# Rotary cross-attention, output projection with residual, and ternary-weight feed-forward block

A Trainium2 kernel in raw Bass, and a series of changes to it. Each change is traced through the code, then its result is given.

The kernel runs five stages in turn: `project`, `attend`, `ternarise`, `mix` and `ffn`, each a block with one program per engine that it uses and semaphores between them. `run_steps` emits a program as some peeled steps, a loop whose body holds four steps, and a peeled tail; `at.back(d)` lets a program work on the tile or group of d steps earlier. In `attend`, 32 groups of four heads pass through a first score product for the row maxima, a second product with the maximum folded in through two extra stack rows, `exponentials`, and `weigh_v`. Score tiles rotate over PSUM banks 4 to 6 under `exp_done`, the first product uses two halves `score_slot` under `scores_ready` and `scores_read`, and bank 7 holds the weighted sums under `pv_done` and `o_saved`. Buffers of two or four slots are reused after counted waits that cover their last reader.

## The inputs

The reference program's inputs, by name, type and shape:

~~~text
x: float32 [4, 512, 512]
ctx_1024: float32 [4, 512, 256]
fside_BxSx2_0: float32 [4, 512, 2]
L0_xattn_Wq: float32 [512, 512]
L0_xattn_Wkv: float32 [256, 1024]
L0_xattn_Wout: float32 [512, 512]
L0_xattn_bout: float32 [512]
L0_ffn_w_fc: float32 [2048, 512]
L0_ffn_w_proj: float32 [512, 2048]
~~~

## The kernel

This version passes the check below. Parts that the changes do not touch are left out, as marked.

~~~python
import math
from contextlib import ExitStack
import concourse.bass as bass
from concourse import mybir
F32 = mybir.dt.float32
BF16 = mybir.dt.bfloat16
F16 = mybir.dt.float16
ACT = mybir.ActivationFunctionType
ALU = mybir.AluOpType
AX = mybir.AxisListType
P = 128
BATCH, SEQ, DIM, CTX = 4, 512, 512, 256
HEADS, HEAD = 32, 16
FFN = 4 * DIM
ROWS = BATCH * SEQ
TILES = ROWS // P
CHUNKS = SEQ // P
KX, KC = DIM // P, CTX // P
KF = FFN // P
GH = 4
HG = HEADS // GH
GROUPS = BATCH * HG
GW = GH * HEAD
PARTS = 3
STACK = 6 * HEAD
AXES, FREQS = 2, 4
ANGLES = AXES * FREQS
LN_EPS, FFN_EPS = 1e-5, 1e-6
Q_B = 128.0
ROUNDER = 1.5 * 2.0 ** 23
TWO_PI_HIGH = 6.28125
TWO_PI_LOW = 2 * math.pi - TWO_PI_HIGH
PI_BELOW = 3.1415925
TURN = 4
class At:
# ... lines 36 to 40 left out
    def back(self, by):
        return At(self.turn, self.k - by)
    def within(self, count):
        return self.looped or 0 <= self.k < count
# ... lines 45 to 47 left out
    def slot(self, m):
        return self.k % m
def run_steps(eng, count, later, head, step):
    for s in range(head):
        step(At(0, s))
    turns = (count - head) // TURN
    with eng.Fori(0, turns) as turn:
        for u in range(TURN):
            step(At(turn, head + u))
    for s in range(head + turns * TURN, count + later):
        step(At(0, s))
def need(eng, semaphore, value):
    if not isinstance(value, int) or value > 0:
        eng.wait_ge(semaphore, value)
def need_apart(eng, semaphore, value, over):
    if not isinstance(value, int) or value > 0:
        eng.wait_ge(semaphore, value).then_inc(over, 1)
def allocators(nc, stack, stage):
    def sb(name, shape, dt):
        return stack.enter_context(nc.sbuf_tensor(f"{stage}_{name}", shape, dt))
    def pb(name, shape, dt):
        return stack.enter_context(nc.psum_tensor(f"{stage}_{name}", shape, dt))
    def sem(name):
        return stack.enter_context(nc.semaphore(f"{stage}_{name}"))
    return sb, pb, sem
def project(nc, x, ctx, pos, wq, wkv, ident, v_all, q_parts, k_parts):
    with ExitStack() as stack:
# ... lines 75 to 126 left out
        PAIR_STORES = 16 * 2 * 2 * PARTS
        START = 1
        waited = sem("waited")
        block = stack.enter_context(nc.Block())
        @block.sync
        def _(sp):
# ... lines 133 to 147 left out
            def store(at):
                pair = at.slot(4) // 2
                for s, where in ((0, k_parts), (1, q_parts)):
# ... lines 151 to 153 left out
                    for part in range(PARTS):
                        for g in range(2):
                            sp.dma_start(view[at.quad, g, part, :, :, pair * 2 * P:(pair + 1) * 2 * P],
                                         parts[g * GW:(g + 1) * GW, pair, s, part]).then_inc(parts_stored[pair], 16)
            def step(at):
                if at.within(TILES) and not (isinstance(at.n, int) and at.n == 0):
                    load_ctx(at)
                    load_x(at)
                if at.back(6).within(TILES) and at.back(6).slot(2) == 1:
                    store(at.back(6))
            run_steps(sp, TILES, 6, 8, step)
            for pair in range(2):
                sp.wait_ge(parts_stored[pair], PAIR_STORES * BATCH + START)
        @block.tensor
        def _(pe):
            def turn_inputs(at):
                r = at.slot(2)
                pe.wait_ge(ctx_loaded[at.slot(TURN)], at.quad * 16 + 16)
                need(pe, ctxT_saved, at.n)
                for k in range(KC):
                    mm = nc.tensor.transpose(ctxT_bank[:, k * P:(k + 1) * P],
                                             ctx_sb[:, at.slot(TURN), k * P:(k + 1) * P], ident[:])
                mm.then_inc(ctx_turned, 1)
                pe.wait_ge(xn_ready, at.n + 1)
                need(pe, xT_saved, at.n)
                for k in range(KX):
                    mm = nc.tensor.transpose(xT_bank[:, k * P:(k + 1) * P], xn[:, r, k * P:(k + 1) * P], ident[:])
                mm.then_inc(x_turned, 1)
            def product(out, lhs, rhs, blocks, done):
                for k in range(blocks):
                    mm = nc.tensor.matmul(out, lhs[:, k * P:(k + 1) * P], rhs[:, k, :],
                                          start=(k == 0), stop=(k == blocks - 1))
                mm.then_inc(done, 1)
            def project_kv(at):
                r = at.slot(2)
# ... lines 189 to 197 left out
            def turn_rotated(at):
                for s in range(2):
                    pe.wait_ge(summed[s], at.n + 1)
                    need(pe, rest_done[s], at.n)
                    for k in range(KX):
                        mm = nc.tensor.transpose(turned_bank[s][:, k * P:(k + 1) * P],
                                                 rotated[s][:, k * P:(k + 1) * P], ident[:])
                    mm.then_inc(turned[s], 1)
            pe.wait_ge(w_ordered, 2)
            pe.wait_ge(w_loaded["wv"], 16)
            def step(at):
                if at.back(2).within(TILES):
                    turn_inputs(at.back(2))
                if at.back(3).within(TILES):
                    project_kv(at.back(3))
                if at.back(4).within(TILES):
                    turn_rotated(at.back(4))
                if at.back(3).within(TILES):
                    project_q(at.back(3))
            run_steps(pe, TILES, 4, 5, step)
        @block.vector
        def _(dve):
            def make_tables():
                flat = angle[:].rearrange("p t a f -> p (t a f)")
                done = [0]
                def then(ins, more=1):
# ... lines 224 to 252 left out
            def statistics(at):
                r = at.slot(2)
                dve.wait_ge(x_loaded[at.slot(TURN)], at.quad * 16 + 16)
                dve.bn_stats(stats[:, r], x_sb[:, at.slot(TURN)]).then_inc(stats_done, 1)
                need_apart(dve, stats_done, at.n + 1, waited)
                need_apart(dve, xn_ready, at.n - 1, waited)
                dve.bn_aggr(moments[:, r], stats[:, r]).then_inc(stats_ready, 1)
            def normalise(at):
# ... lines 261 to 285 left out
            def part_now(at, s, part):
                half = at.slot(2)
                return parts[:, at.slot(4) // 2, s, part, :, half * P:(half + 1) * P]
# ... lines 289 to 291 left out
            def step(at):
                if at.within(TILES) and not (isinstance(at.n, int) and at.n == 0):
                    statistics(at)
                if at.back(1).within(TILES):
                    normalise(at.back(1))
                if at.back(3).within(TILES):
                    rope_products(at.back(3), 0)
                if at.back(4).within(TILES):
                    take_first(at.back(4), 0)
                    take_first(at.back(4), 1)
                if at.back(3).within(TILES):
                    rope_products(at.back(3), 1)
            run_steps(dve, TILES, 4, 5, step)
        @block.scalar
        def _(act):
            def part_now(at, s, part):
                half = at.slot(2)
                return parts[:, at.slot(4) // 2, s, part, :, half * P:(half + 1) * P]
            def order_weights():
                order = lambda t, k: t.rearrange("p k (g h d) -> p (k g) d h", h=GH, d=HEAD)
                plain = lambda t: t.rearrange("p k (g d h) -> p (k g) d h", h=GH, d=HEAD)
                act.wait_ge(w_loaded["wk"], 16)
                nc.scalar.copy(plain(wk_sb[:]), order(wk_raw[:], KC)).then_inc(w_ordered, 1)
                act.wait_ge(w_loaded["wq"], 16)
                nc.scalar.copy(plain(wq_sb[:]), order(w_raw[:], KX)).then_inc(w_ordered, 1)
            def save_inputs(at):
                r = at.slot(2)
                act.wait_ge(ctx_turned, at.n + 1)
                need(act, v_projected, at.n - 1)
                nc.scalar.copy(ctxT[:, r], ctxT_bank).then_inc(ctxT_saved, 1)
                act.wait_ge(x_turned, at.n + 1)
                need(act, projected[1], at.n - 1)
                nc.scalar.copy(xT[:, r], xT_bank).then_inc(xT_saved, 1)
            def save_v(at):
                need_apart(act, v_projected, at.n + 1, waited)
                out = v_all[:].rearrange("p (b g) c e -> p b c g e", b=BATCH)[:, at.quad, at.slot(CHUNKS)]
                nc.scalar.copy(out, v_bank.rearrange("p (g e) -> p g e", g=HG)).then_inc(v_saved, 1)
            def first_two(at, s):
                pair = at.slot(4) // 2
                need(act, parts_stored[pair], at.quad * PAIR_STORES + START)
                act.wait_ge(turned[s], at.n + 1)
                nc.scalar.copy(part_now(at, s, 0), turned_bank[s].rearrange("p (k c) -> p k c", k=KX)
                               ).then_inc(first_done[s], 1)
                act.wait_ge(rest_done[s], at.n + 1)
                nc.scalar.copy(part_now(at, s, 1), rest[s][:].rearrange("p (k c) -> p k c", k=KX)
                               ).then_inc(second_done[s], 1)
            order_weights()
# ... lines 339 to 344 left out
            def step(at):
                if at.back(2).within(TILES):
                    save_inputs(at.back(2))
                if at.back(4).within(TILES):
                    first_two(at.back(4), 0)
                if at.back(3).within(TILES):
                    save_v(at.back(3))
                if at.back(4).within(TILES):
                    first_two(at.back(4), 1)
            run_steps(act, TILES, 4, 5, step)
        @block.gpsimd
        def _(pool):
            def spread(at):
                r = at.slot(2)
                need_apart(pool, stats_ready, at.n + 1, waited)
                need_apart(pool, xn_ready, at.n - 1, waited)
                pool.tensor_scalar(rstd[:, r, 0:1], moments[:, r, 1:2], LN_EPS, None, ALU.add).then_inc(power_ready, 1)
                pool.wait_ge(power_ready, at.n + 2)
# ... lines 363 to 376 left out
            def step(at):
                if at.within(TILES):
                    spread(at)
                if at.back(3).within(TILES):
                    sum_products(at.back(3), 0)
                if at.back(4).within(TILES):
                    last_part(at.back(4), 0)
                    last_part(at.back(4), 1)
                if at.back(3).within(TILES):
                    sum_products(at.back(3), 1)
            run_steps(pool, TILES, 4, 5, step)
def attend(nc, ident16, v_all, q_parts, k_parts, o_all):
    with ExitStack() as stack:
# ... lines 390 to 395 left out
        neg_max = sb("neg_max", [P, 2, GH * CHUNKS], F32)
        max_parts = sb("max_parts", [P, 2, 2 * GH * CHUNKS], BF16)
        max_rows = sb("max_rows", [2 * GH * CHUNKS, 2, P], BF16)
        banks = pb("banks", [P, 8, SEQ], F32)
        score_slot = [banks[:, 0:2], banks[:, 2:4]]
        PV_BANK = banks[:, 7]
        ST_BANK = [4 + k % 3 for k in range(15)] + [5]
        ST_BEFORE = [max(j for j in range(k - 16, k) if ST_BANK[j % 16] == ST_BANK[k]) for k in range(16)]
        STACK_LOADS = 16 * 7
        stacks_loaded = [sem(f"stacks_loaded_{i}") for i in range(TURN)]
        max_loaded = [sem(f"max_loaded_{i}") for i in range(TURN)]
        ones_ready, v_staged = sem("ones_ready"), sem("v_staged")
        scores_ready, scores_read = sem("scores_ready"), sem("scores_read")
        neg_ready, high_ready, split_ready = sem("neg_ready"), sem("high_ready"), sem("split_ready")
        st_ready, exp_done = sem("st_ready"), sem("exp_done")
        pv_done, o_saved = sem("pv_done"), sem("o_saved")
        def score_use(at, j):
            if at.looped or at.n > 0:
                return at.n * 9 - 1 + j + (j >= 3)
            return j
        def turn_use(at):
            return at.n * 9 + 11 - (3 if not at.looped and at.n == GROUPS - 1 else 0)
        waited = sem("waited")
        block = stack.enter_context(nc.Block())
        @block.sync
        def _(sp):
            def load_stacks(at):
                slot = at.slot(TURN)
                need(sp, st_ready, (at.n - TURN + 1) * 16)
                for stack_sb, where, runs in (
                    (q_stack, q_parts, ((0, 0, 3), (3, 0, 2), (5, 0, 1))),
                    (k_stack, k_parts, ((0, 1, 1), (1, 0, 1), (2, 0, 1), (3, 0, 3))),
                ):
                    src = where[at.n].rearrange("t (d h) c -> (t d) (h c)", h=GH)
                    for to, part, count in runs:
                        sp.dma_start(
                            stack_sb[to * HEAD:(to + count) * HEAD, slot].rearrange("p h c -> p (h c)"),
                            src[part * HEAD:(part + count) * HEAD],
                        ).then_inc(stacks_loaded[slot], 16)
            def load_max(at):
                sp.wait_ge(scores_read, turn_use(at) + 1)
                sp.dma_start(
                    q_stack[STACK:STACK + 2, at.slot(TURN)].rearrange("p h (c q) -> p (h c) q", c=CHUNKS),
                    max_rows[:, at.slot(2)],
                ).then_inc(max_loaded[at.slot(TURN)], 16)
            def step(at):
                if at.within(GROUPS):
                    load_stacks(at)
                if at.back(2).within(GROUPS):
                    load_max(at.back(2))
            run_steps(sp, GROUPS, 3, 4, step)
        @block.tensor
        def _(pe):
            def scores(at, j):
                head, slot = j // 2, at.slot(TURN)
                if j == 0:
                    pe.wait_ge(stacks_loaded[slot], at.quad * STACK_LOADS + STACK_LOADS)
                need(pe, scores_read, score_use(at, j) - (2 if j == 3 and (at.looped or at.n > 0) else 1))
                for i in range(2):
                    c = j % 2 * 2 + i
                    mm = nc.tensor.matmul(score_slot[j % 2][:, i],
                                          q_stack[0:STACK, slot, head, c * P:(c + 1) * P],
                                          k_stack[0:STACK, slot, head, :], start=True, stop=True)
                mm.then_inc(scores_ready, 1)
            def turn_max(at):
                pe.wait_ge(split_ready, at.n + 1)
                need(pe, scores_read, turn_use(at))
                out = score_slot[0][0:2 * GH * CHUNKS, 0, 0:P // 2].bitcast(BF16)
                nc.tensor.transpose(out, max_parts[:, at.slot(2)], ident16[:]).then_inc(scores_ready, 1)
            def scores_turned(at, k):
                c, head, slot = k // GH, k % GH, at.slot(TURN)
                if k == 0:
                    pe.wait_ge(max_loaded[slot], at.quad * 16 + 16)
                need(pe, exp_done, at.n * 16 + ST_BEFORE[k] + 1)
                nc.tensor.matmul(banks[:, ST_BANK[k]], k_stack[0:STACK + 2, slot, head, c * P:(c + 1) * P],
                                 q_stack[0:STACK + 2, slot, head, :], start=True, stop=True).then_inc(st_ready, 1)
            def weigh_v(at, c):
                pe.wait_ge(exp_done, at.n * 16 + GH * (c + 1))
                if c == 0:
                    pe.wait_ge(v_staged, at.n + 1)
                    need(pe, o_saved, at.n)
                for j in range(GH):
                    mm = nc.tensor.matmul(PV_BANK[32 * j:32 * j + 32], v_ones[:, at.slot(2), c, j, :],
                                          probs[:, c, j, :], start=(c == 0), stop=(c == CHUNKS - 1))
                mm.then_inc(pv_done, 1)
            pe.wait_ge(ones_ready, 2)
            def step(at):
                turned, before = at.back(2), at.back(3)
                for c in range(CHUNKS):
                    if turned.within(GROUPS):
                        scores_turned(turned, 4 * c)
                        scores_turned(turned, 4 * c + 1)
                    if at.within(GROUPS):
                        scores(at, 2 * c)
                    if c == 0 and before.within(GROUPS):
                        weigh_v(before, CHUNKS - 1)
                    if c > 0 and turned.within(GROUPS):
                        weigh_v(turned, c - 1)
                    if turned.within(GROUPS):
                        scores_turned(turned, 4 * c + 2)
                        scores_turned(turned, 4 * c + 3)
                    if c == 1 and at.back(1).within(GROUPS):
                        turn_max(at.back(1))
                    if at.within(GROUPS):
                        scores(at, 2 * c + 1)
            run_steps(pe, GROUPS, 3, 4, step)
        @block.vector
        def _(dve):
            def row_maxima(at, j):
                dve.wait_ge(scores_ready, score_use(at, j) + 1)
                if j == 0:
                    need(dve, split_ready, at.n - 1)
                dve.tensor_reduce(maxima[:, at.slot(2), 2 * j:2 * j + 2], score_slot[j % 2],
                                  AX.X, ALU.max).then_inc(scores_read, 1)
            def save_turned(at):
                dve.wait_ge(scores_ready, turn_use(at) + 1)
                last = at.back(2)
                if last.looped or last.n >= 0:
                    dve.wait_ge(max_loaded[last.slot(TURN)], last.quad * 16 + 16)
                dve.tensor_copy(max_rows[:, at.slot(2)],
                                score_slot[0][0:2 * GH * CHUNKS, 0, 0:P // 2].bitcast(BF16)
                                ).then_inc(scores_read, 1)
            dve.memset(v_ones[:], 1.0).then_inc(ones_ready, 1)
            dve.memset(k_stack[STACK:STACK + 2], 1.0).then_inc(ones_ready, 1)
            def step(at):
                for j in range(2 * GH):
                    if j == 3 and at.back(1).within(GROUPS):
                        save_turned(at.back(1))
                    if at.within(GROUPS):
                        row_maxima(at, j)
            run_steps(dve, GROUPS, 2, 4, step)
        @block.scalar
        def _(act):
            def exponentials(at, k):
                c, head = k // GH, k % GH
                act.wait_ge(st_ready, at.n * 16 + k + 1)
                if head == 0:
                    need(act, pv_done, (at.n - 1) * CHUNKS + c + 1)
                nc.scalar.activation(probs[:, c, head, :], banks[:, ST_BANK[k]], ACT.Exp,
                                     scale=1 / math.sqrt(HEAD)).then_inc(exp_done, 1)
            def save_sums(at):
                need_apart(act, pv_done, (at.n + 1) * CHUNKS, waited)
                nc.scalar.copy(o_all[:, at.n], PV_BANK).then_inc(o_saved, 1)
            def step(at):
                for k in range(16):
                    if at.back(2).within(GROUPS):
                        exponentials(at.back(2), k)
                    if k == 3 and at.back(3).within(GROUPS):
                        save_sums(at.back(3))
            run_steps(act, GROUPS, 3, 4, step)
        @block.gpsimd
        def _(pool):
            def stage_v(at):
                need(pool, pv_done, (at.n - 1) * CHUNKS)
                pool.tensor_copy(v_ones[:, at.slot(2), :, :, 0:HEAD],
                                 v_all[:, at.n].rearrange("p c (h d) -> p c h d", h=GH)).then_inc(v_staged, 1)
            def split_maxima(at):
                r, half = at.slot(2), GH * CHUNKS
                need_apart(pool, scores_read, score_use(at, 7) + 1, waited)
                pool.tensor_scalar(neg_max[:, r], maxima[:, r], -1.0, None, ALU.mult).then_inc(neg_ready, 1)
                need_apart(pool, neg_ready, at.n + 1, waited)
                if at.looped or at.n >= 2:
                    need_apart(pool, scores_ready, turn_use(at.back(2)) + 1, waited)
                pool.tensor_scalar(max_parts[:, r, 0:half], neg_max[:, r], 1.0, None, ALU.mult
                                   ).then_inc(high_ready, 1)
                pool.wait_ge(high_ready, at.n + 1)
                pool.tensor_tensor(max_parts[:, r, half:2 * half], neg_max[:, r], max_parts[:, r, 0:half],
                                   ALU.subtract).then_inc(split_ready, 1)
            pool.wait_ge(ones_ready, 1)
            def step(at):
                if at.back(1).within(GROUPS):
                    stage_v(at.back(1))
                if at.within(GROUPS):
                    split_maxima(at)
            run_steps(pool, GROUPS, 2, 4, step)
def ternarise(nc, w_fc, w_proj, ident16, fcT, projT, gammas):
    with ExitStack() as stack:
        sb, pb, sem = allocators(nc, stack, "ternarise")
        WIDTH = FFN * DIM // P
# ... lines 575 to 587 left out
        PIECES = WIDTH // FFN
        waited = sem("waited")
        block = stack.enter_context(nc.Block())
        @block.sync
        def _(sp):
            sp.dma_start(raw[0][:].rearrange("p (o d) -> p o d", d=DIM),
                         w_fc.rearrange("(o p) d -> p o d", p=P)).then_inc(loaded[0], 16)
            sp.dma_start(raw[1][:].rearrange("p (o d) -> p o d", d=FFN),
                         w_proj.rearrange("(o p) d -> p o d", p=P)).then_inc(loaded[1], 16)
        @block.vector
        def _(dve):
            dve.memset(ones[:], 1.0).then_inc(ones_ready, 1)
            for w in range(2):
                dve.wait_ge(loaded[w], 16)
                dve.tensor_reduce(sums[:, w:w + 1], raw[w][:], AX.X, ALU.add,
                                  apply_absolute_value=True).then_inc(summed, 1)
            for w in range(2):
                dve.wait_ge(total_ready, w + 1)
                dve.tensor_scalar(gammas[:, w:w + 1], banks[:, w, 0:1], 1.0 / (FFN * DIM), None, ALU.mult
                                  ).then_inc(gamma_ready, 1)
                dve.wait_ge(gamma_ready, 3 * w + 1)
                dve.tensor_scalar(gamma_eps[:, w:w + 1], gammas[:, w:w + 1], FFN_EPS, None, ALU.add
                                  ).then_inc(gamma_ready, 1)
                dve.wait_ge(gamma_ready, 3 * w + 2)
                dve.tensor_scalar(limit[:, w, 0:1], gamma_eps[:, w:w + 1], 0.5, None, ALU.mult)
                dve.tensor_scalar(limit[:, w, 1:2], gamma_eps[:, w:w + 1], -0.5, None, ALU.mult
                                  ).then_inc(gamma_ready, 1)
                dve.wait_ge(gamma_ready, 3 * w + 3)
                for i in range(PIECES):
                    n, piece = w * PIECES + i, slice(i * FFN, (i + 1) * FFN)
                    need(dve, ternary_ready, n - 1)
                    dve.tensor_scalar(below[:, n % 2], raw[w][:, piece], limit[:, w, 1:2], None, ALU.is_lt
                                      ).then_inc(cut, 1)
                    dve.wait_ge(cut, n + 1)
                    dve.scalar_tensor_tensor(ternary[w][:, piece], raw[w][:, piece], limit[:, w, 0:1],
                                             below[:, n % 2], ALU.is_gt, ALU.subtract).then_inc(ternary_ready, 1)
        @block.tensor
        def _(pe):
            pe.wait_ge(ones_ready, 1)
            for w in range(2):
                pe.wait_ge(summed, w + 1)
                nc.tensor.matmul(banks[:, w, 0:1], ones[:], sums[:, w:w + 1], start=True, stop=True
                                 ).then_inc(total_ready, 1)
            for n in range(2 * PIECES * 2):
                pe.wait_ge(ternary_ready, n // 2 + 1)
                need(pe, saved, n - 1)
                out = banks[:, 2 + n % 2].bitcast(F16)
                w, first = n // (2 * PIECES), n % (2 * PIECES) * 8
                for i in range(8):
                    mm = nc.tensor.transpose(out[:, i * P:(i + 1) * P],
                                             ternary[w][:, (first + i) * P:(first + i + 1) * P], ident16[:])
                mm.then_inc(turned, 1)
        @block.scalar
        def _(act):
            for n in range(4 * PIECES):
                act.wait_ge(turned, n + 1)
                src = banks[:, 2 + n % 2].bitcast(F16)
                m = n % (2 * PIECES)
                if n < 2 * PIECES:
                    out = fcT[:].rearrange("p k (o q) -> p o k q", q=P)[:, 2 * m:2 * m + 2]
                    src = src.rearrange("p (o k q) -> p o k q", o=2, k=KX)
                    for o in range(2):
                        ins = nc.scalar.copy(out[:, o], src[:, o])
                else:
                    out = projT[:, m % 2 * 8:m % 2 * 8 + 8, m // 2 * P:(m // 2 + 1) * P]
                    ins = nc.scalar.copy(out, src.rearrange("p (k q) -> p k q", k=8))
                ins.then_inc(saved, 1)
            act.wait_ge(saved, 4 * PIECES)
def mix(nc, x, wout, bout, ident, ident16, o_all, gammas, x1, uT, row_scale):
    with ExitStack() as stack:
# ... lines 658 to 685 left out
        quant_step, u_step, u_ready, u_turned, uT_saved = (
            sem("quant_step"), sem("u_step"), sem("u_ready"), sem("u_turned"), sem("uT_saved"))
        waited = sem("waited")
        block = stack.enter_context(nc.Block())
        @block.sync
        def _(sp):
            x_rows = x.rearrange("b (c p) d -> (b c) p d", p=P)
            sp.dma_start(bout_sb[:], bout.rearrange("(a d) -> a d", a=1).to_broadcast([P, DIM])
                         ).then_inc(bout_loaded, 16)
            def load(at):
                need(sp, x_bias_ready, at.n - TURN + 1)
                sp.dma_start(x_in[:, at.slot(TURN)], x_rows[at.n]).then_inc(x_in_loaded[at.slot(TURN)], 16)
                need(sp, rows_ready, at.n - 1)
                c = at.slot(CHUNKS)
                sp.dma_start(o_in[:, at.slot(2)],
                             o_all[:].rearrange("p (b g) q -> p b g q", b=BATCH)[:, at.quad, :, c * P:(c + 1) * P]
                             ).then_inc(o_in_loaded[at.slot(2)], 16)
            load(At(0, 0))
            sp.dma_start(wout_sb[:], wout.rearrange("(k p) n -> p k n", p=P)).then_inc(wout_loaded, 16)
            for s in range(1, TURN):
                load(At(0, s))
            run_steps(sp, TILES - TURN, 0, 0, lambda at: load(at.back(-TURN)))
        @block.tensor
        def _(pe):
            def turn_sums(at):
                need(pe, attn_ready, at.n)
                pe.wait_ge(o_in_loaded[at.slot(2)], at.use_of_two * 16)
                for g in range(HG):
                    mm = nc.tensor.transpose(rows_bank[:, g // 4, g % 4 * P:(g % 4 + 1) * P],
                                             o_in[:, at.slot(2), g, :], ident[:])
                mm.then_inc(rows_ready, 1)
            def turn_attn(at):
                pe.wait_ge(attn_ready, at.n + 1)
                need(pe, attnT_saved, at.n)
                for k in range(KX):
                    mm = nc.tensor.transpose(attnT_bank[:, k * P:(k + 1) * P],
                                             attn[:, at.slot(2), k * P:(k + 1) * P], ident[:])
                mm.then_inc(attn_turned, 1)
            def project_out(at):
                pe.wait_ge(attnT_saved, at.n + 1)
                need(pe, x1_ready, at.n)
                for k in range(KX):
                    mm = nc.tensor.matmul(y_bank, attnT[:, at.slot(2), k * P:(k + 1) * P], wout_sb[:, k, :],
                                          start=(k == 0), stop=(k == KX - 1))
                mm.then_inc(y_ready, 1)
            def turn_u(at):
                pe.wait_ge(u_ready, at.n + 1)
                need(pe, uT_saved, at.n)
                for part in range(2):
                    for k in range(KX):
                        i = part * KX + k
                        mm = nc.tensor.transpose(uT_bank[:, i * P:(i + 1) * P],
                                                 u_parts[:, at.slot(2), part, k * P:(k + 1) * P], ident16[:])
                mm.then_inc(u_turned, 1)
            pe.wait_ge(wout_loaded, 16)
            def step(at):
                if at.within(TILES):
                    turn_sums(at)
                if at.back(1).within(TILES):
                    turn_attn(at.back(1))
                if at.back(4).within(TILES):
                    turn_u(at.back(4))
                if at.back(2).within(TILES):
                    project_out(at.back(2))
            run_steps(pe, TILES, 4, 5, step)
        @block.vector
        def _(dve):
            def divide(at):
                rows = rows_bank.rearrange("p a (m e) -> p (a m) e", e=2 * HEAD)
                dve.wait_ge(rows_ready, at.n + 1)
                dve.reciprocal(inverse[:], rows[:, :, HEAD]).then_inc(inverse_ready, 1)
# ... lines 757 to 761 left out
            def add_residual(at):
                dve.wait_ge(y_ready, at.n + 1)
                dve.wait_ge(x_bias_ready, at.n + 1)
                dve.tensor_tensor(x1[:, at.n], y_bank, x_bias[:, at.slot(2)], ALU.add).then_inc(x1_ready, 1)
                need_apart(dve, x1_ready, at.n + 1, waited)
                dve.bn_stats(stats[:], x1[:, at.n]).then_inc(stats_done, 1)
                need_apart(dve, stats_done, at.n + 1, waited)
                need_apart(dve, scale_ready, at.n - 1, waited)
                dve.bn_aggr(moments[:, at.slot(2)], stats[:]).then_inc(stats_ready, 1)
            def quantise(at):
# ... lines 772 to 796 left out
            def step(at):
                if at.back(3).within(TILES):
                    quantise(at.back(3))
                if at.within(TILES):
                    divide(at)
                if at.back(2).within(TILES):
                    add_residual(at.back(2))
            run_steps(dve, TILES, 3, 5, step)
        @block.scalar
        def _(act):
            def save_attn(at):
                act.wait_ge(attn_turned, at.n + 1)
                need(act, y_ready, at.n - 1)
                nc.scalar.copy(attnT[:, at.slot(2)], attnT_bank).then_inc(attnT_saved, 1)
            def save_u(at):
                need_apart(act, u_turned, at.n + 1, waited)
                nc.scalar.copy(uT[:, at.n], uT_bank).then_inc(uT_saved, 1)
            def step(at):
                if at.back(1).within(TILES):
                    save_attn(at.back(1))
                if at.back(4).within(TILES):
                    save_u(at.back(4))
            run_steps(act, TILES, 4, 5, step)
        @block.gpsimd
        def _(pool):
            def add_bias(at):
                pool.wait_ge(x_in_loaded[at.slot(TURN)], at.quad * 16 + 16)
                need(pool, x1_ready, at.n - 1)
                pool.tensor_tensor(x_bias[:, at.slot(2)], x_in[:, at.slot(TURN)], bout_sb[:], ALU.add
                                   ).then_inc(x_bias_ready, 1)
            def spread(at):
# ... lines 828 to 830 left out
                def then(ins):
                    count[0] += 1
                    ins.then_inc(spread_step, 1)
                    need_apart(pool, spread_step, at.n * 6 + count[0], waited)
                need_apart(pool, stats_ready, at.n + 1, waited)
                need_apart(pool, scale_ready, at.n - 1, waited)
                then(pool.tensor_scalar(now(0), moments[:, r, 1:2], LN_EPS, None, ALU.add))
                then(pool.tensor_tensor(now(1), now(0), half_power[:], ALU.pow))
# ... lines 839 to 845 left out
            pool.wait_ge(bout_loaded, 16)
            def step(at):
                if at.within(TILES):
                    add_bias(at)
                if at.back(2).within(TILES):
                    spread(at.back(2))
            run_steps(pool, TILES, 2, 5, step)
def ffn(nc, ident16, o_all, uT, row_scale, gammas, x1, fcT, projT, out):
    with ExitStack() as stack:
        sb, pb, sem = allocators(nc, stack, "ffn")
        spare = o_all[:].rearrange("p g q -> p (g q)")
        h = spare[:, 0:2 * FFN].rearrange("p (s c) -> p s c", s=2)
        h_parts = spare[:, 2 * FFN:4 * FFN].bitcast(F16).rearrange("p (s t c) -> p s t c", s=2, t=2)
# ... lines 859 to 875 left out
        QUARTERS = FFN // DIM
        waited = sem("waited")
        block = stack.enter_context(nc.Block())
        @block.sync
        def _(sp):
            out_rows = out.rearrange("b (c p) d -> (b c) p d", p=P)
            def store(at):
                sp.wait_ge(y_ready, at.n + 1)
                sp.dma_start(out_rows[at.n], y[:, at.slot(2)]).then_inc(out_stored[at.slot(2)], 16)
            run_steps(sp, TILES, 0, 4, store)
            for i in range(2):
                sp.wait_ge(out_stored[i], 16 * TILES // 2)
        @block.tensor
        def _(pe):
            def expand(at, o):
                need(pe, h_ready, (at.n - 1) * QUARTERS + o + 1)
                for k in range(KX):
                    for part in range(2):
                        mm = nc.tensor.matmul(banks[:, o], uT[:, at.n, (part * KX + k) * P:(part * KX + k + 1) * P],
                                              fcT[:, k, o * DIM:(o + 1) * DIM],
                                              start=(k + part == 0), stop=(k == KX - 1 and part == 1))
                mm.then_inc(fc_ready, 1)
            def turn_h(at, j):
                if j == 0:
                    pe.wait_ge(parts_ready, at.n + 1)
                need(pe, hT_saved, at.n * 4 + j - 1)
                for i in range(8):
                    first = (j % 2 * 8 + i) * P
                    mm = nc.tensor.transpose(banks[:, 4 + j % 2].bitcast(F16)[:, i * P:(i + 1) * P],
                                             h_parts[:, at.slot(2), j // 2, first:first + P], ident16[:])
                mm.then_inc(h_turned, 1)
            def contract(at):
                pe.wait_ge(hT_saved, at.n * 4 + 4)
                need(pe, y_ready, at.n - 1)
                for k in range(KF):
                    for part in range(2):
                        mm = nc.tensor.matmul(banks[:, 6 + at.slot(2)],
                                              hT[:, at.slot(2), part * 2 + k // 8, k % 8, :], projT[:, k, :],
                                              start=(k + part == 0), stop=(k == KF - 1 and part == 1))
                mm.then_inc(proj_ready, 1)
            def step(at):
                before = at.back(2)
                for half in range(2):
                    if before.within(TILES):
                        turn_h(before, 2 * half)
                        turn_h(before, 2 * half + 1)
                    if at.within(TILES):
                        expand(at, 2 * half)
                        expand(at, 2 * half + 1)
                if before.within(TILES):
                    contract(before)
            run_steps(pe, TILES, 2, 5, step)
        @block.scalar
        def _(act):
            def activate(at, o):
                need_apart(act, fc_ready, at.n * QUARTERS + o + 1, waited)
                if o == 0:
                    need_apart(act, parts_ready, at.n - 1, waited)
                nc.scalar.activation(h[:, at.slot(2), o * DIM:(o + 1) * DIM], banks[:, o], ACT.Gelu,
                                     scale=row_scale[:, at.n]).then_inc(h_ready, 1)
            def save_turned(at, j):
                act.wait_ge(h_turned, at.n * 4 + j + 1)
                need(act, proj_ready, at.n - 1)
                nc.scalar.copy(hT[:, at.slot(2), j].rearrange("p k r -> p (k r)"),
                               banks[:, 4 + j % 2].bitcast(F16)).then_inc(hT_saved, 1)
            def step(at):
                before = at.back(2)
                for half in range(2):
                    if before.within(TILES):
                        save_turned(before, 2 * half)
                        save_turned(before, 2 * half + 1)
                    if at.within(TILES):
                        activate(at, 2 * half)
                        activate(at, 2 * half + 1)
            run_steps(act, TILES, 2, 5, step)
        @block.vector
        def _(dve):
            def statistics(at):
                r = at.slot(2)
                for o in range(QUARTERS):
                    dve.wait_ge(h_ready, at.n * QUARTERS + o + 1)
                    dve.bn_stats(stats[:, o], h[:, r, o * DIM:(o + 1) * DIM]).then_inc(stats_done, 1)
                need_apart(dve, stats_done, at.n * QUARTERS + QUARTERS, waited)
                dve.bn_aggr(moments[:, r], stats[:].rearrange("p o s -> p (o s)")).then_inc(stats_ready, 1)
            def quantise(at):
# ... lines 961 to 995 left out
            def step(at):
                if at.back(3).within(TILES):
                    finish(at.back(3))
                if at.back(1).within(TILES):
                    statistics(at.back(1))
                    quantise(at.back(1))
            run_steps(dve, TILES, 3, 5, step)
        @block.gpsimd
        def _(pool):
            def spread(at):
                r = at.slot(2)
                need_apart(pool, stats_ready, at.n + 1, waited)
                need_apart(pool, scale_ready, at.n - 1, waited)
                pool.tensor_scalar(powers[:, r, 0:1], moments[:, r, 1:2], FFN_EPS, None, ALU.add
                                   ).then_inc(eps_added, 1)
                pool.wait_ge(eps_added, at.n + 1)
                pool.tensor_tensor(powers[:, r, 1:2], powers[:, r, 0:1], half_power[:], ALU.pow
                                   ).then_inc(spread_ready, 1)
            pool.memset(half_power[:], -0.5).then_inc(power_set, 1)
            pool.wait_ge(power_set, 1)
            run_steps(pool, TILES, 0, 4, spread)
def xattn_ffn(nc, x, ctx, pos, wq, wkv, wout, bout, w_fc, w_proj, out):
    q_parts = nc.dram_tensor("q_parts", [GROUPS, PARTS, GW, SEQ], BF16).ap()
    k_parts = nc.dram_tensor("k_parts", [GROUPS, PARTS, GW, SEQ], BF16).ap()
    with ExitStack() as stack:
# ... lines 1021 to 1027 left out
            def _(pool):
                for n, square in enumerate((ident, identh, identb)):
                    pool.memset(square[:], 0.0).then_inc(filled, 1)
                    pool.wait_ge(filled, 2 * n + 1)
                    pool.affine_select(out=square[:], in_=square[:], compare_op=ALU.not_equal, fill=1.0, base=0,
                                       pattern=[[-1, P]], channel_multiplier=1).then_inc(filled, 1)
        with ExitStack() as attention:
            sb2, _, _ = allocators(nc, attention, "kept")
            o_all = sb2("o_all", [P, GROUPS, SEQ], F32)
            with nc.sbuf_tensor("v_all", [P, GROUPS, CHUNKS, GW], F32) as v_all:
# ... lines 1038 to 1048 left out
_INS = ["x", "ctx_1024", "fside_BxSx2_0", "L0_xattn_Wq", "L0_xattn_Wkv", "L0_xattn_Wout", "L0_xattn_bout",
        "L0_ffn_w_fc", "L0_ffn_w_proj"]
_OUTS = [((BATCH, SEQ, DIM), "float32")]
def kernel(**inputs):
# ... lines 1053 to 1058 left out
    for name in _INS:
        a = _np.ascontiguousarray(inputs[name])
        arrays[f"in_{name}_dram"] = a
        args.append(nc.dram_tensor(f"in_{name}_dram", a.shape, _mybir.dt.from_np(a.dtype), kind="ExternalInput").ap())
    for i, (shape, dtype) in enumerate(_OUTS):
        dt = _mybir.dt.from_np(_np.dtype(dtype))
        args.append(nc.dram_tensor(f"out_{i}_dram", shape, dt, kind="ExternalOutput").ap())
# ... lines 1066 to 1070 left out
~~~

## The check

Each version is built for the chip and then run in the instruction-level simulator with its race detector on. The run must end, and the outputs must be finite and agree with the reference within bounds. A version can fail by a data race (a PSUM bank conflict among them), a semaphore race, a deadlock, NaN or inf, wrong values, a read of memory that it has not written, or a refusal by the build. The simulator fills memory that was never written with NaN and refuses most reads of bytes that still belong to an earlier tile.

## Change 1, to the kernel above

~~~diff
--- before.py
+++ after.py
@@ -399,7 +399,7 @@
         banks = pb("banks", [P, 8, SEQ], F32)
         score_slot = [banks[:, 0:2], banks[:, 2:4]]
         PV_BANK = banks[:, 7]
-        ST_BANK = [4 + k % 3 for k in range(15)] + [5]
+        ST_BANK = [4 + k % 3 for k in range(14)] + [5, 6]
         ST_BEFORE = [max(j for j in range(k - 16, k) if ST_BANK[j % 16] == ST_BANK[k]) for k in range(16)]
         STACK_LOADS = 16 * 7
         stacks_loaded = [sem(f"stacks_loaded_{i}") for i in range(TURN)]
@@ -465,6 +465,8 @@
             def scores_turned(at, k):
                 c, head, slot = k // GH, k % GH, at.slot(TURN)
                 if k == 0:
+                    if not at.looped:
+                        pe.wait_ge(ones_ready, 2)
                     pe.wait_ge(max_loaded[slot], at.quad * 16 + 16)
                 need(pe, exp_done, at.n * 16 + ST_BEFORE[k] + 1)
                 nc.tensor.matmul(banks[:, ST_BANK[k]], k_stack[0:STACK + 2, slot, head, c * P:(c + 1) * P],
@@ -478,7 +480,6 @@
                     mm = nc.tensor.matmul(PV_BANK[32 * j:32 * j + 32], v_ones[:, at.slot(2), c, j, :],
                                           probs[:, c, j, :], start=(c == 0), stop=(c == CHUNKS - 1))
                 mm.then_inc(pv_done, 1)
-            pe.wait_ge(ones_ready, 2)
             def step(at):
                 turned, before = at.back(2), at.back(3)
                 for c in range(CHUNKS):
@@ -515,15 +516,18 @@
                 dve.tensor_copy(max_rows[:, at.slot(2)],
                                 score_slot[0][0:2 * GH * CHUNKS, 0, 0:P // 2].bitcast(BF16)
                                 ).then_inc(scores_read, 1)
-            dve.memset(v_ones[:], 1.0).then_inc(ones_ready, 1)
-            dve.memset(k_stack[STACK:STACK + 2], 1.0).then_inc(ones_ready, 1)
+            def save_sums(at):
+                need_apart(dve, pv_done, (at.n + 1) * CHUNKS, waited)
+                dve.tensor_copy(o_all[:, at.n], PV_BANK).then_inc(o_saved, 1)
             def step(at):
                 for j in range(2 * GH):
                     if j == 3 and at.back(1).within(GROUPS):
                         save_turned(at.back(1))
                     if at.within(GROUPS):
                         row_maxima(at, j)
-            run_steps(dve, GROUPS, 2, 4, step)
+                    if j == 1 and at.back(3).within(GROUPS):
+                        save_sums(at.back(3))
+            run_steps(dve, GROUPS, 3, 4, step)
         @block.scalar
         def _(act):
             def exponentials(at, k):
@@ -533,15 +537,10 @@
                     need(act, pv_done, (at.n - 1) * CHUNKS + c + 1)
                 nc.scalar.activation(probs[:, c, head, :], banks[:, ST_BANK[k]], ACT.Exp,
                                      scale=1 / math.sqrt(HEAD)).then_inc(exp_done, 1)
-            def save_sums(at):
-                need_apart(act, pv_done, (at.n + 1) * CHUNKS, waited)
-                nc.scalar.copy(o_all[:, at.n], PV_BANK).then_inc(o_saved, 1)
             def step(at):
                 for k in range(16):
                     if at.back(2).within(GROUPS):
                         exponentials(at.back(2), k)
-                    if k == 3 and at.back(3).within(GROUPS):
-                        save_sums(at.back(3))
             run_steps(act, GROUPS, 3, 4, step)
         @block.gpsimd
         def _(pool):
@@ -561,7 +560,10 @@
                 pool.wait_ge(high_ready, at.n + 1)
                 pool.tensor_tensor(max_parts[:, r, half:2 * half], neg_max[:, r], max_parts[:, r, 0:half],
                                    ALU.subtract).then_inc(split_ready, 1)
+            pool.memset(v_ones[:], 1.0).then_inc(ones_ready, 1)
             pool.wait_ge(ones_ready, 1)
+            pool.memset(k_stack[STACK:STACK + 2].bitcast(mybir.dt.uint32), 0x3F803F80).then_inc(ones_ready, 1)
+            pool.wait_ge(ones_ready, 2)
             def step(at):
                 if at.back(1).within(GROUPS):
                     stage_v(at.back(1))
~~~

The change lets the last two score tiles use banks 5 and 6, moves `save_sums` from the scalar to the vector engine, moves both memsets to gpsimd, and relocates the `ones_ready` wait into `scores_turned`. Two things are to be checked: whether `save_sums` can wait on `pv_done` inside the vector order without a circular wait, and whether the uint32 memset leaves bf16 ones in `k_stack` before `scores_turned` reads them.

In `step` the tensor program issues `scores(at, 0)`, then `weigh_v(before, CHUNKS - 1)`, then `scores(at, 1)`, with `before` at `at.back(3)`. The vector program runs `row_maxima(at, 1)`, which needs `scores(at, 1)`, and then `save_sums(at.back(3))`, whose count `(at.n + 1) * CHUNKS` is that same `weigh_v`, ahead of it on TensorE. The next `weigh_v(turned, 0)` waits for `o_saved` behind `scores(at, 2)`, which needs only the read by `row_maxima(at, 0)`. No circle forms, and the new tail step 34 saves group 31.

0x3F80 is 1.0 in bf16, so `0x3F803F80` is two of them; its set bits run from 29 down to 7, so even fp32 holds it exactly. The Trainium skill's GPSIMD page says consecutive Pool instructions are no barrier between cores; `pool.wait_ge(ones_ready, 1)` separates the two memsets. The second raises `ones_ready` to 2. `scores_turned` first runs at step 2, not looped, and waits for 2 before reading rows 96 and 97; `scores` reads only rows 0 to 95.

Verdict: it passes the check.

Result: the version passed the check.

## Change 2, to the kernel above

~~~diff
--- before.py
+++ after.py
@@ -563,8 +563,8 @@
                                    ALU.subtract).then_inc(split_ready, 1)
             pool.wait_ge(ones_ready, 1)
             def step(at):
-                if at.back(1).within(GROUPS):
-                    stage_v(at.back(1))
+                if at.back(2).within(GROUPS):
+                    stage_v(at.back(2))
                 if at.within(GROUPS):
                     split_maxima(at)
             run_steps(pool, GROUPS, 2, 4, step)
@@ -747,7 +747,7 @@
                     turn_u(at.back(4))
                 if at.back(2).within(TILES):
                     project_out(at.back(2))
-            run_steps(pe, TILES, 4, 5, step)
+            run_steps(pe, TILES, 4, 4, step)
         @block.vector
         def _(dve):
             def divide(at):
~~~

The change runs `stage_v` one step later on gpsimd in `attend`, and makes the tensor program of `mix` peel four steps instead of five. Two things are to be checked: whether `stage_v` still signals `v_staged` for every group in time for `weigh_v` without a circular wait, and whether the `uT_saved` wait in `turn_u` is valid when tile 0 runs inside the loop.

At step t gpsimd now runs `stage_v` for group t - 2, and `weigh_v(turned, 0)` needs it at `c == 1` of tensor step t. That `stage_v` waits on `pv_done` for `(at.n - 1) * CHUNKS` = 4(t - 3), completed by `weigh_v` of group t - 4, chunk 3, in tensor step t - 1. It is also the last reader of the same `v_ones` slot. Ahead on gpsimd stands `split_maxima` of group t - 1, which needs `row_maxima` 7 of that group, whose scores end tensor step t - 1. Everything awaited precedes the waiting `weigh_v`, so there is no circle. The tail reaches step 33, so group 31 is staged and `v_staged` reaches 32.

In `mix`, `run_steps(pe, TILES, 4, 4, step)` loops steps 4 to 15. `at.back(4)` starts at k = 0, which is tile 0 and slot 0. `need(pe, uT_saved, at.n)` then emits a wait for 0, which an untouched semaphore meets; tile 1 waits for 1, the `save_u` of tile 0. Tiles 12 to 15 follow in the tail, so all 16 run in order.

Verdict: it passes the check.

Result: the version passed the check.

## Change 3, to the kernel above

~~~diff
--- before.py
+++ after.py
@@ -214,7 +214,7 @@
                     turn_rotated(at.back(4))
                 if at.back(3).within(TILES):
                     project_q(at.back(3))
-            run_steps(pe, TILES, 4, 5, step)
+            run_steps(pe, TILES, 4, 4, step)
         @block.vector
         def _(dve):
             def make_tables():
@@ -301,7 +301,7 @@
                     take_first(at.back(4), 1)
                 if at.back(3).within(TILES):
                     rope_products(at.back(3), 1)
-            run_steps(dve, TILES, 4, 5, step)
+            run_steps(dve, TILES, 4, 4, step)
         @block.scalar
         def _(act):
             def part_now(at, s, part):
@@ -328,7 +328,7 @@
                 nc.scalar.copy(out, v_bank.rearrange("p (g e) -> p g e", g=HG)).then_inc(v_saved, 1)
             def first_two(at, s):
                 pair = at.slot(4) // 2
-                need(act, parts_stored[pair], at.quad * PAIR_STORES + START)
+                need(act, parts_stored[pair], at.quad * PAIR_STORES)
                 act.wait_ge(turned[s], at.n + 1)
                 nc.scalar.copy(part_now(at, s, 0), turned_bank[s].rearrange("p (k c) -> p k c", k=KX)
                                ).then_inc(first_done[s], 1)
~~~

In `project`, the tensor and vector programs peel four steps instead of five, and `first_two` drops `START` from its `parts_stored` wait. Two things are to be checked: whether `at.quad * PAIR_STORES` on `parts_stored` guarantees that all earlier stores have read `parts` before it is overwritten, and whether the `rest_done` wait in `turn_rotated` is valid when tile 0 runs inside the loop.

For one quad and pair, `store` issues 2 operands times 3 parts times 2 halves, 12 DMAs, each with `.then_inc(parts_stored[pair], 16)`: 192, the value of `PAIR_STORES`. Four quads give 768, yet the sync program ends on `PAIR_STORES * BATCH + START` = 769, so one unit of `START` comes from outside the stores. Before the change, `first_two` of tile 0 waited for that unit alone, so it arrives before any store of what `first_two` writes.

At tile 4, `at.quad` is 1 and the wait is now 192, which 1 + 191 meets. The Trainium skill's DMA page says a transfer's engines each post their own increment, and only the full 16 shows that all has landed. One engine of one store may still be reading `parts` when the scalar copy overwrites it through `part_now(at, s, 0)`; `turned[s]` counts transposes, not stores.

In `turn_rotated`, `at.back(4)` starts the loop at k = 0, so `need(pe, rest_done[s], at.n)` waits for 0 and then 1. That place holds; the `parts_stored` wait does not.

Verdict: it fails with a semaphore race.

Result: the version failed with a semaphore race.

~~~text
SemaphoreRace: Activation (I-1122) waits for semaphore $145 project_parts_stored_0 >= 192, which can be met part-way through SP (I-112) (incremented it to 17), SP (I-113) (incremented it to 33), SP (I-114) (incremented it to 49), SP (I-115) (incremented it to 65), SP (I-116) (incremented it to 81), SP (I-117) (incremented it to 97), SP (I-120) (incremented it to 113), SP (I-121) (incremented it to 129), SP (I-122) (incremented it to 145), SP (I-123) (incremented it to 161), SP (I-124) (incremented it to 177), SP (I-125) (incremented it to 193): on hardware the wait may pass before all of it has landed.
~~~

## Change 4, to the kernel above

~~~diff
--- before.py
+++ after.py
@@ -399,7 +399,7 @@
         banks = pb("banks", [P, 8, SEQ], F32)
         score_slot = [banks[:, 0:2], banks[:, 2:4]]
         PV_BANK = banks[:, 7]
-        ST_BANK = [4 + k % 3 for k in range(15)] + [5]
+        ST_BANK = [4 + k % 3 for k in range(14)] + [5, 6]
         ST_BEFORE = [max(j for j in range(k - 16, k) if ST_BANK[j % 16] == ST_BANK[k]) for k in range(16)]
         STACK_LOADS = 16 * 7
         stacks_loaded = [sem(f"stacks_loaded_{i}") for i in range(TURN)]
@@ -540,7 +540,7 @@
                 for k in range(16):
                     if at.back(2).within(GROUPS):
                         exponentials(at.back(2), k)
-                    if k == 3 and at.back(3).within(GROUPS):
+                    if k == 1 and at.back(3).within(GROUPS):
                         save_sums(at.back(3))
             run_steps(act, GROUPS, 3, 4, step)
         @block.gpsimd
~~~

The change assigns the last two score tiles of a group to banks 5 and 6, and runs `save_sums` after `exponentials` 1 instead of after 3. Two things are to be checked: whether `ST_BEFORE` makes each `scores_turned` wait on `exp_done` for the last read of its bank, and whether `save_sums` can wait on `pv_done` at its new position without blocking the `exponentials` that `weigh_v` depends on.

`ST_BANK` becomes 4, 5, 6 repeated through k = 12 (bank 4) and k = 13 (bank 5), then 5 and 6. `ST_BEFORE` is computed from it: -4, -2, -1 for k = 0, 1, 2; k - 3 for k = 3 to 13; then 13 and 11. `exponentials` run in order and raise `exp_done` once each, so `at.n * 16 + ST_BEFORE[k] + 1` covers the last reader of the bank. For k = 14 that is exponential 13, whose own wait is only for `scores_turned` 13, issued earlier. For k = 2 it is exponential 15 of the previous group.

At step t the scalar program runs exponentials 0 and 1 of group t - 2, then `save_sums` of group t - 3. Its `pv_done` count comes from `weigh_v(before, CHUNKS - 1)`, which follows `scores_turned` 0 and 1 and `scores(at, 0)` on TensorE. That `weigh_v` needs `exp_done` at 16(t - 2), reached in scalar step t - 1, and `scores(at, 0)` needs only vector reads and its stack loads, which wait for `st_ready` at 16(t - 3), from tensor step t - 2. Nothing it awaits is behind `save_sums`. Exponentials 2 and 3, which `weigh_v(turned, 0)` needs, then follow.

Verdict: it passes the check.

Result: the version passed the check.

## Change 5, on top of change 4

~~~diff
--- before.py
+++ after.py
@@ -399,7 +399,7 @@
         banks = pb("banks", [P, 8, SEQ], F32)
         score_slot = [banks[:, 0:2], banks[:, 2:4]]
         PV_BANK = banks[:, 7]
-        ST_BANK = [4 + k % 3 for k in range(14)] + [5, 6]
+        ST_BANK = [4 + k % 3 for k in range(15)] + [5]
         ST_BEFORE = [max(j for j in range(k - 16, k) if ST_BANK[j % 16] == ST_BANK[k]) for k in range(16)]
         STACK_LOADS = 16 * 7
         stacks_loaded = [sem(f"stacks_loaded_{i}") for i in range(TURN)]
@@ -410,11 +410,14 @@
         st_ready, exp_done = sem("st_ready"), sem("exp_done")
         pv_done, o_saved = sem("pv_done"), sem("o_saved")
         def score_use(at, j):
-            if at.looped or at.n > 0:
-                return at.n * 9 - 1 + j + (j >= 3)
-            return j
+            first = at.n * 9 - 1 if at.looped or at.n > 0 else 0
+            return first + j + (1 if j >= 2 and (at.looped or at.n > 0) else 0)
         def turn_use(at):
-            return at.n * 9 + 11 - (3 if not at.looped and at.n == GROUPS - 1 else 0)
+            return at.n * 9 + 10 - (2 if not at.looped and at.n == GROUPS - 1 else 0)
+        def score_parity(at, j):
+            return (9 * at.k - 1 + j + (j >= 2)) % 2 if at.looped or at.n > 0 else j % 2
+        def turn_parity(at):
+            return (9 * at.k + 10) % 2
         waited = sem("waited")
         block = stack.enter_context(nc.Block())
         @block.sync
@@ -450,10 +453,10 @@
                 head, slot = j // 2, at.slot(TURN)
                 if j == 0:
                     pe.wait_ge(stacks_loaded[slot], at.quad * STACK_LOADS + STACK_LOADS)
-                need(pe, scores_read, score_use(at, j) - (2 if j == 3 and (at.looped or at.n > 0) else 1))
+                need(pe, scores_read, score_use(at, j) - 1)
                 for i in range(2):
                     c = j % 2 * 2 + i
-                    mm = nc.tensor.matmul(score_slot[j % 2][:, i],
+                    mm = nc.tensor.matmul(score_slot[score_parity(at, j)][:, i],
                                           q_stack[0:STACK, slot, head, c * P:(c + 1) * P],
                                           k_stack[0:STACK, slot, head, :], start=True, stop=True)
                 mm.then_inc(scores_ready, 1)
~~~

The change restores the `ST_BANK` list, renumbers `score_use` and `turn_use`, and has `scores` choose its half of `score_slot` by a new `score_parity`. Two things are to be checked: whether `row_maxima`, `turn_max` and `save_turned` use `score_slot` halves consistent with those `scores` writes, and whether the renumbered `scores_ready` and `scores_read` counts match the order in which `turn_max` and `scores(at, 2)` are issued and read.

For group 1, `score_parity(at, 2)` is (9 - 1 + 2 + 1) % 2 = 1, so `scores(at, 2)` writes `score_slot[1]`. `row_maxima(at, 2)` still reads `score_slot[j % 2]`, half 0, where `turn_max` writes and `save_turned` reads. That takes maxima from the wrong half. The read is ordered behind `turn_max`, so at j = 2 this fault gives wrong maxima and no race.

The vector order is unchanged: eight `row_maxima` of group 0, three of group 1, then `save_turned` of group 0. Their `scores_read` increments are 1 to 8, 9 to 11, and 12. `turn_use` of group 0 is now 10, so `load_max` waits for `turn_use(at) + 1` = 11. That count is reachable: `turn_max` needs ten reads and gives the twelfth `scores_ready`, which `row_maxima(at, 2)` awaits. Read 11 therefore comes from `row_maxima`, and the sync DMA may read `max_rows` while `dve.tensor_copy(max_rows[:, at.slot(2)],` still writes it. No wait orders the two, a data race during execution and so before any output is compared.

Verdict: it fails with a data race.

Result: the version failed with a data race.

~~~text
RaceCondition: Single-core race (core 0)
READ(attend_max_rows) without proper synchronization with prior op WRITE(attend_max_rows) which is DVE instruction #207, but this READ is only synchronized with DVE instructions through #206. The current op is SDMA packets on HWDGE queue of SP (qSPDynamicHW) engines 0,1 (#153 on engine 0).
Prior Instruction I-2842 : DVE TensorCopy wait:S[attend_scores_ready]>=11 out=[dt.bfloat16@attend_max_rows_set:[[256, 32], [1, 128]]] in=[dt.bfloat16@attend_banks_set:[[8192, 32], [1, 128]]]  update:S[attend_scores_read]++1
[cut]
~~~
